# Transformer block with masked multi-head attention and top-two mixture of experts

A Trainium2 kernel in raw Bass, and a series of changes to it. Each change is traced through the code, then its result is given.

Eight batches pass through a front that normalises rows of `acc`, forms query and key stacks in DRAM, and computes values and router logits. Each batch then runs 16 attention groups: the tensor engine fills the three `bX` banks with scores and the two `bD` buffers with maxima work, the scalar engine takes `bX` with `Exp`, and the vector engine drains `bD`. Pool zeroes `slot_x`, scatters normalised rows into expert slots, splits expert weights and gathers results, while two experts run after each of four turns. Every queue is ordered by explicit semaphores: `s_x`/`s_xd` count fills and takes of `bX`, `s_d`/`s_dd` those of `bD`, and DMA semaphores rise by 16 per transfer.

## The inputs

The reference program's inputs, by name, type and shape:

~~~text
L0_attn_x: float32 [8, 512, 128]
L0_attn_wq_w: float32 [128, 128]
L0_attn_wq_b: float32 [128]
L0_attn_wk_w: float32 [128, 128]
L0_attn_wk_b: float32 [128]
L0_attn_wv_w: float32 [128, 128]
L0_attn_wv_b: float32 [128]
L0_attn_wo_w: float32 [128, 128]
L0_attn_wo_b: float32 [128]
L0_ffn_gate_w: float32 [128, 8]
L0_ffn_c_fc: float32 [8, 128, 512]
L0_ffn_fc_bias: float32 [8, 1, 512]
L0_ffn_c_proj: float32 [8, 512, 128]
L0_ffn_proj_bias: float32 [8, 1, 128]
~~~

## The kernel

This version passes the check below. Parts that the changes do not touch are left out, as marked.

~~~python
from contextlib import ExitStack
import concourse.bass as bass
from concourse import mybir
from concourse.alu_op_type import AluOpType as ALU
F32 = mybir.dt.float32
F32R = mybir.dt.float32r
I32 = mybir.dt.int32
ACT = mybir.ActivationFunctionType
AX = mybir.AxisListType
P = 128
B, T, C = 8, 512, 128
H, DH = 16, 8
E, TOPK = 8, 2
HID = 4 * C
N = B * T
CAP = int(1.25 * N * TOPK / E)
SLOTS = E * CAP
NT = N // P
TT = T // P
HC = HID // P
ST = CAP // P
SCALE = float(DH) ** -0.5
EPS = 1e-5
MASKED = -float(2 ** 100)
UH = 8
UNITS = H // UH
GROUPS = 2 * TT
GB = UNITS * GROUPS
LEAD = 8
HALVES = 2 * UNITS
QUAD = 4
STRIP = P // QUAD
ROW_MASK = 3 * DH
ROW_MAX = ROW_MASK + 1
NR_MAX, NR_EXP = ROW_MASK + 1, ROW_MASK + 3
HI, LO = (1, 0), (0, 1)
BIGSLOT = 4.0 * SLOTS
CH = [(0, 512), (512, 512), (1024, 256)]
NCH = len(CH)
KN = TOPK * NT
EXPERTS_FROM, EXPERTS_TO = 2, 6
assert 2 * (EXPERTS_TO - EXPERTS_FROM) == E
COMBINED_BY_POOL = 2
N_CONST, N_LATER = 8, 3
WR_DMAS, LOAD_DMAS, MAX_DMAS = 4, 8, 4
ZERO_DMAS = 10
D_FIRST = (LEAD + 4) * 2
D_TURN = GB * 2 + 3
D_EXPERTS = 2 * 2 * NCH
D_EXPERTS_FROM = D_FIRST + EXPERTS_FROM * D_TURN + D_TURN
class Count:
    def __init__(self, since=0):
        self.count, self.since = 0, since
    def step(self, k=1):
        self.count += k
        self.since += k
    def value(self, k=0):
        return self.count + k
def x_filled(b, g):
    n = b * GB + g
    experts_before = sum(n > (turn + 1) * GB + 3 for turn in range(EXPERTS_FROM, EXPERTS_TO))
    attn_turned = (n - 2) // GB if n >= 2 else 0
    return 1 + 4 * (n + 1) + (n + 3) // 4 + attn_turned + 2 * HC * NCH * experts_before
def maxima_taken(m):
    return x_filled(0, 4 * (m - 1)) + 1 if m else 1
BETWEEN = [("rows", 0), ("rows", 1), ("results", 0), ("rows", 2), ("results", 1), ("results", 2)]
def build(nc, x, wq, wk, wv, gate, wo, bq, bk, bv, bo, c_fc, fcb, c_proj, pjb, ident_d, prefix_d, keys_d, tail_d, out):
    with ExitStack() as ctx:
        def sb(name, shape, dt=F32):
            return ctx.enter_context(nc.sbuf_tensor(name, shape, dt))
        def ps(name, shape=(P, 512)):
            return ctx.enter_context(nc.psum_tensor(name, list(shape), F32))
        def sem(name):
            return ctx.enter_context(nc.semaphore(name))
        q_rows = nc.dram_tensor("q_rows", [B, H, ROW_MASK, T], F32, kind="Internal").ap()
        k_rows = nc.dram_tensor("k_rows", [B, H, ROW_MAX, T], F32, kind="Internal").ap()
        slot_x = nc.dram_tensor("slot_x", [SLOTS, C], F32, kind="Internal").ap()
        slot_y = nc.dram_tensor("slot_y", [SLOTS, C], F32, kind="Internal").ap()
# ... lines 79 to 91 left out
        K = [sb(f"K{u}", [P, 2, T], F32R) for u in range(UNITS)]
        Q = [sb(f"Q{u}", [P, 2, T], F32R) for u in range(UNITS)]
# ... lines 94 to 196 left out
        slot_y_v = slot_y.rearrange("(e s p) c -> e p s c", s=ST, p=P)
        def rows(t, b, k=0, n=TT):
            return t[:, bass.ds(b * TT + k, n), :]
        def wait(eng, s, value):
            if value > 0:
                eng.wait_ge(s, value)
        def each_batch(step):
            for b in range(B):
                step(b, b % 2)
        def each_turn(turn):
            for b in range(B):
                turn(b, EXPERTS_FROM <= b < EXPERTS_TO, b == B - 1)
        def gathered(b, n):
            n += (b % 4) * TOPK * TT
            return xn_all[:, n, :] if b < 4 else hid_f[:, n * C:(n + 1) * C]
        block = ctx.enter_context(nc.Block())
        @block.sync
        def _(sp):
            def load_x(b):
                sp.dma_start(rows(acc, b), rows(x_v, b)).then_inc(s_xin[b], 16)
# ... lines 217 to 229 left out
            def write_stacks(b, q):
                sp.wait_ge(s_lo, b * 2 + 2)
                for w, stack in ((0, q_rows), (1, k_rows)):
                    three = stack[b, :, 0:ROW_MASK, :].rearrange("h (c r) t -> h c (r t)", r=3)
                    sp.dma_start(three[:, :, 0:2 * T], parts[w, q].rearrange("p s t -> p (s t)")).then_inc(s_wr[b], 16)
                    sp.dma_start(three[:, :, 2 * T:3 * T], parts[w, q][:, HI[w], :]).then_inc(s_wr[b], 16)
            def load_quad(b, u, q):
                h0 = u * UH + QUAD * q
                if u == 0 and q == 0:
                    sp.wait_ge(s_wr[b], WR_DMAS * 16)
                    sp.wait_ge(s_wm[b % 2], b // 2 * 16 + 16)
                for h in range(QUAD):
                    for tile, stack, n in ((Q[u], q_rows, ROW_MASK), (K[u], k_rows, ROW_MAX)):
                        sp.dma_start(tile[STRIP * h:STRIP * h + n, q, :].bitcast(F32), stack[b, h0 + h]
                                     ).then_inc(s_load[u][q], 16)
            def max_rows(u, q, m):
                sp.wait_ge(s_xd, maxima_taken(m))
                for h in range(QUAD):
                    at = STRIP * h + ROW_MAX
                    sp.dma_start(Q[u][at:at + 2, q, :].bitcast(F32), nmT[q][2 * h:2 * h + 2, :].bitcast(F32)
                                 ).then_inc(s_nq[q], 16)
            for b in range(3):
                write_stacks(b, b % 2)
# ... lines 253 to 262 left out
            def load_rows(e):
                sp.dma_start(xe[:], slot_x_v[e]).then_inc(s_xe, 16)
            def load_experts(b):
                e = b * 2 - 2 * EXPERTS_FROM
                sp.wait_ge(s_put, KN * 16)
                load_rows(e)
                for q in range(2):
                    sp.dma_start(wfc[q][:], c_fc[e + q]).then_inc(s_w[q], 16)
                    sp.dma_start(wpj[q][:], c_pj_v[e + q]).then_inc(s_w[q], 16)
                    sp.dma_start(fcb_s[q][:], fcb[e + q]).then_inc(s_w[q], 16)
                    sp.dma_start(pjb_s[q][:], pjb[e + q].to_broadcast([P, C])).then_inc(s_w[q], 16)
            def experts(b):
                e0 = b * 2 - 2 * EXPERTS_FROM
                before = (b - EXPERTS_FROM) * (D_TURN + D_EXPERTS) + D_EXPERTS_FROM
                sp.wait_ge(s_dd, before + NCH)
                load_rows(e0 + 1)
                for q in range(2):
                    sp.wait_ge(s_dd, before + (3 + q) * NCH)
                    sp.dma_start(slot_y_v[e0 + q], ye[:]).then_inc(s_slot, 16)
            c_pj_v = c_proj.rearrange("e (h p) c -> e p h c", p=P)
            def turn(b, with_experts, last):
                m = b * HALVES + 2
                if last:
                    max_rows(1, 0, m)
                    max_rows(1, 1, m + 1)
                    return
                sp.wait_ge(s_x, x_filled(b, 3))
                load_quad(b + 1, 0, 0)
                max_rows(1, 0, m)
                sp.wait_ge(s_x, x_filled(b, 7))
                load_quad(b + 1, 0, 1)
                max_rows(1, 1, m + 1)
                sp.wait_ge(s_x, x_filled(b, 11))
                load_quad(b + 1, 1, 0)
                max_rows(0, 0, m + 2)
                if with_experts:
                    load_experts(b)
                sp.wait_ge(s_x, x_filled(b, 15))
                load_quad(b + 1, 1, 1)
                max_rows(0, 1, m + 3)
                if with_experts:
                    experts(b)
            each_turn(turn)
            for b in (*range(COMBINED_BY_POOL, B - 1), *range(COMBINED_BY_POOL), B - 1):
                if b < COMBINED_BY_POOL:
                    sp.wait_ge(s_comb_p, b + 1)
                else:
                    sp.wait_ge(s_comb, b + 1 - COMBINED_BY_POOL)
                sp.dma_start(rows(out_v, b), rows(acc, b)).then_inc(s_out, 16)
            sp.wait_ge(s_out, B * 16)
        @block.gpsimd
        def _(pool):
            for tile in (*Q, *K):
                nc.gpsimd.memset(tile[:].bitcast(F32), 1.0).then_inc(s_ones, 1)
            pool.wait_ge(s_const, N_CONST * 16)
            pool.wait_ge(s_later, N_LATER * 16)
            nc.gpsimd.memset(ones_r[:].bitcast(F32), 1.0)
            nc.gpsimd.tensor_copy(prefix_r[:], prefix[:]).then_inc(s_prefix, 1)
            def front(b, q):
                pool.wait_ge(s_xn, b + 1)
                pool.wait_ge(s_xT, b + 1)
                wait(pool, s_wm[q], b // 2 * 16)
                if b > 0:
                    add_bv(b - 1)
                nc.gpsimd.tensor_scalar(mrow[q][:], xT[q][0:1, :], 0.0, MASKED, ALU.is_equal, ALU.mult).then_inc(s_mask, 1)
                pool.wait_ge(s_mask, b + 1)
                pool.dma_start(k_rows[bass.ds(b, 1), :, ROW_MASK, :], mrow[q][:, None, :].bitcast(F32).to_broadcast([1, H, T])
                               ).then_inc(s_wm[q], 16)
            def add_bv(b):
                pool.wait_ge(s_ve, b * 2 + 2)
                nc.gpsimd.tensor_tensor(rows(v_all, b), rows(v_all, b), bv_s[:, None, :].to_broadcast([P, TT, C]), ALU.add)
            each_batch(front)
            add_bv(B - 1)
            for n in range(2):
                nc.gpsimd.memset(v_aug[n][:], 0.0).then_inc(s_fill, 1)
                pool.wait_ge(s_fill, 1 + 3 * n)
                for q in range(2):
                    va = v_aug[n][:].rearrange("p j (u r) c -> p (j u) r c", u=UNITS)
                    nc.gpsimd.memset(va[:, :, 4 * q:4 * q + 4, 16 + q], 1.0).then_inc(s_fill, 1)
            steps = [0]
            def link(ins):
                ins.then_inc(s_slots, 1)
                steps[0] += 1
                pool.wait_ge(s_slots, steps[0])
            pool.wait_ge(s_ranks, 1)
            pool.wait_ge(s_scan, 1)
            flat = [t.rearrange("p n e -> p (n e)") for t in (scan[:], total[:], rank[:], hot[:].bitcast(F32))]
            link(nc.gpsimd.tensor_tensor(flat[0], flat[0], flat[1], ALU.subtract))
# ... lines 351 to 358 left out
            link(nc.gpsimd.tensor_tensor(slot_f[:], r_at, keep[:], ALU.mult))
            link(nc.gpsimd.tensor_tensor(slot_f[:], slot_f[:], r_base, ALU.add))
            nc.gpsimd.tensor_copy(get_i[:], slot_f[:])
            link(nc.gpsimd.tensor_scalar(put_f[:], keep[:], -BIGSLOT, BIGSLOT, ALU.mult, ALU.add))
            link(nc.gpsimd.tensor_tensor(put_f[:], put_f[:], slot_f[:], ALU.add))
            pool.wait_ge(s_prob, 1)
            nc.gpsimd.tensor_tensor(wgt[:], prob[:], keep[:], ALU.mult)
            link(nc.gpsimd.tensor_copy(put_i[:], put_f[:]))
            for b in range(B):
                pool.wait_ge(s_wr[b], WR_DMAS * 16)
            per = SLOTS * C // P // ZERO_DMAS
            nc.gpsimd.memset(hid_f[:, 0:per], 0.0).then_inc(s_fill, 1)
            pool.wait_ge(s_fill, 7)
            pool.wait_ge(s_nq[0], MAX_DMAS * 16)
            for h in range(ZERO_DMAS):
                pool.dma_start(slot_x.rearrange("(p h r) c -> h p (r c)", p=P, h=ZERO_DMAS)[h], hid_f[:, 0:per]
                               ).then_inc(s_zero, 16)
                pool.wait_ge(s_zero, h * 16 + 16)
            nc.gpsimd.tensor_tensor(acc[:], acc[:], bo_s[:, None, :].to_broadcast([P, NT, C]), ALU.add).then_inc(s_bo, 1)
            pool.wait_ge(s_xn, B)
            for k in range(TOPK):
                for n in range(NT):
                    col = k * NT + n
                    pool.indirect_dma_start(slot_x, bass.IndirectOffsetOnAxis(ap=put_i[:, col:col + 1], axis=0),
                                            xn_all[:, n, :], None, bounds_check=SLOTS - 1, oob_is_err=False
                                            ).then_inc(s_put, 16)
            for b in range(EXPERTS_FROM, EXPERTS_TO):
                for q in range(2):
                    steps_before = (b * 2 - 2 * EXPERTS_FROM + q) * 2
                    pool.wait_ge(s_w[q], b * 64 - (EXPERTS_FROM - 1) * 64)
                    wide = "p (h c) -> p h c"
                    nc.gpsimd.tensor_tensor(wfc_parts[q][0][:].rearrange(wide, c=P), wfc[q][:].rearrange(wide, c=P),
                                            ones[:, None, :].to_broadcast([P, HC, P]), ALU.mult).then_inc(s_split, 1)
                    pool.wait_ge(s_split, steps_before + 1)
                    nc.gpsimd.tensor_tensor(wfc_parts[q][1][:], wfc[q][:], wfc_parts[q][0][:].bitcast(F32), ALU.subtract
                                            ).then_inc(s_split, 1)
            pool.wait_ge(s_slot, E * 16 + 16)
            for b in range(B):
                for k in range(TOPK):
                    for n in range(TT):
                        col = k * NT + b * TT + n
                        pool.indirect_dma_start(gathered(b, k * TT + n), None, slot_y,
                                                bass.IndirectOffsetOnAxis(ap=get_i[:, col:col + 1], axis=0),
                                                bounds_check=SLOTS - 1, oob_is_err=False).then_inc(s_get[b], 16)
            for b in range(B):
                pool.wait_ge(s_get[b], TOPK * TT * 16)
            for b in range(COMBINED_BY_POOL):
                got = xn_all[:, b * TOPK * TT:(b + 1) * TOPK * TT, :].rearrange("p (k n) c -> p k n c", k=TOPK)
# ... lines 407 to 411 left out
                link(nc.gpsimd.tensor_tensor(rows(acc, b), rows(acc, b), got[:, 0], ALU.add))
                nc.gpsimd.tensor_tensor(rows(acc, b), rows(acc, b), got[:, 1], ALU.add).then_inc(s_comb_p, 1)
        @block.scalar
        def _(act):
            def high(b, q):
                if b > 1:
                    act.wait_ge(s_wr[b - 2], WR_DMAS * 16)
                for w, bias in ((0, bq_s), (1, bk_s)):
                    act.wait_ge(s_qk, b * 2 + w + 1)
                    nc.scalar.activation(parts[w, q][:, HI[w], :].bitcast(F32R), bQK[w][:], ACT.Identity, bias=bias[:]
                                         ).then_inc(s_hi, 1)
            def values(b):
                for h in range(2):
                    act.wait_ge(s_vg, b * 2 + h + 1)
                    pv = bD[h][:, 0, 0:2 * (C + E)].rearrange("p (n c) -> p n c", n=2)
                    nc.scalar.copy(rows(v_all, b, 2 * h, 2), pv[:, :, 0:C])
                    nc.scalar.copy(rows(logit, b, 2 * h, 2), pv[:, :, C:C + E]).then_inc(s_ve, 1)
            def front(b, q):
                act.wait_ge(s_var, b + 1)
                if b == 0:
                    act.wait_ge(s_eps, 1)
                nc.scalar.activation(std[q][:], mv[q][:, :, 1], ACT.Sqrt, bias=eps[:]).then_inc(s_std, 1)
                if b > 0:
                    high(b - 1, 1 - q)
                    values(b - 1)
                act.wait_ge(s_tp, b + 1)
                wait(act, s_vg, (b - 1) * 2)
                wait(act, s_mask, b - 1)
                nc.scalar.copy(xT[q], bX[q][:]).then_inc(s_xT, 1)
            each_batch(front)
# ... lines 442 to 448 left out
            x = Count()
            def next_x():
                act.wait_ge(s_x, x.value(1))
                return bX[x.value() % 3]
            def taken(ins):
                ins.then_inc(s_xd, 1)
                x.step()
            def maxima(m, q):
                wait(act, s_nq[q], m // 2 * (MAX_DMAS * 16))
                taken(nc.scalar.copy(nmT[q][:], next_x()[0:8, :]))
            def group(b, g, last=False, first=False):
                n = b * GB + g
                if g % 4 == 1 and not (last and g // 4 == 3):
                    maxima(b * HALVES + g // 4 + 1, (g // 4 + 1) % 2)
                if g == 1 and not first:
                    sums(b * UNITS - 1)
                if g == GROUPS + 1:
                    sums(b * UNITS)
                if g == 3 and b < B - 1:
                    fill_v(b + 1)
                for i in range(QUAD):
                    if i == 0:
                        wait(act, s_pv, n - 1)
                    if i == 3 and g == 2 and not first:
                        take_attnT()
                    taken(nc.scalar.activation(probs[:, (g % 2) * 4 + i, :], next_x()[:], ACT.Exp, scale=SCALE))
            def take_attnT():
                taken(nc.scalar.copy(attnT[:], next_x()[:]))
            def fill_v(b):
                wait(act, s_pv, (b - 1) * GB)
                if b == 0:
                    act.wait_ge(s_fill, 6)
                va = v_aug[b % 2][:].rearrange("p j (u r) c -> p (j u) r c", u=UNITS)
                vs = rows(v_all, b).rearrange("p j (u r c) -> p (j u) r c", u=UNITS, c=DH)
                for q in range(2):
                    last = nc.scalar.copy(va[:, :, 4 * q:4 * q + 4, DH * q:DH * (q + 1)], vs[:, :, 4 * q:4 * q + 4, :])
                last.then_inc(s_vaug, 1)
            def sums(unit):
                act.wait_ge(s_pv, (unit + 1) * GROUPS)
                nc.scalar.copy(pv_s[:], bPV[:]).then_inc(s_pvo, 1)
            def experts(b):
                before = (b - EXPERTS_FROM) * (D_TURN + D_EXPERTS) + D_EXPERTS_FROM
                for q in range(2):
                    e = b * 2 - 2 * EXPERTS_FROM + q
                    for c, (c0, w) in enumerate(CH):
                        at = NCH + BETWEEN.index(("rows", c)) if q else c
                        act.wait_ge(s_d, before + at + 1)
                        nc.scalar.copy(xeT[0][:, c0:c0 + w], bD[(before + at) % 2][:, 0, 0:w]).then_inc(s_xhi, 1)
                    for hc in range(HC):
                        for c, (c0, w) in enumerate(CH):
                            taken(nc.scalar.activation(hid[:, hc, c0:c0 + w], next_x()[:, 0:w], ACT.Gelu,
                                                       bias=fcb_s[q][:, hc:hc + 1]))
# ... lines 501 to 504 left out
            def turn(b, with_experts, last):
                for g in range(4, GB):
                    group(b, g, last)
                if last:
                    sums(b * UNITS + 1)
                    take_attnT()
                    return
                for g in range(4):
                    group(b + 1, g)
                if with_experts:
                    experts(b)
            each_turn(turn)
        @block.vector
        def _(dve):
            chain = [0]
            def link(ins):
                ins.then_inc(s_chain, 1)
                chain[0] += 1
                dve.wait_ge(s_chain, chain[0])
            F = 2
            def moments(b, q):
                dve.wait_ge(s_xin[b], 16)
                for k in range(TT):
                    last = nc.vector.bn_stats(stats[q][:, k, :], rows(acc, b, k, 1).rearrange("p n c -> p (n c)"))
                last.then_inc(s_chain, 1)
                dve.wait_ge(s_chain, b * F + 1 if b == 0 else b * F)
                for k in range(TT):
                    last = nc.vector.bn_aggr(mv[q][:, k, :], stats[q][:, k, :])
                last.then_inc(s_var, 1)
            def norm(b, q):
                dve.wait_ge(s_std, b + 1)
                nc.vector.reciprocal(rstd[q][:], std[q][:]).then_inc(s_chain, 1)
                dve.wait_ge(s_chain, (b + 1) * F if b == B - 1 else (b + 1) * F + 1)
                for k in range(TT):
                    last = nc.vector.tensor_scalar(rows(xn_all, b, k, 1).rearrange("p n c -> p (n c)"),
                                                   rows(acc, b, k, 1).rearrange("p n c -> p (n c)"),
                                                   mv[q][:, k, 0:1], rstd[q][:, k:k + 1], ALU.subtract, ALU.mult)
                last.then_inc(s_xn, 1)
            def late(b, q):
                for w, bias in ((0, bq_s), (1, bk_s)):
                    dve.wait_ge(s_hi, b * 2 + w + 1)
                    nc.vector.scalar_tensor_tensor(out=parts[w, q][:, LO[w], :].bitcast(F32R), in0=bQK[w][:], scalar=bias[:],
                                                   in1=parts[w, q][:, HI[w], :], op0=ALU.add, op1=ALU.subtract).then_inc(s_lo, 1)
            def front(b, q):
                if b < B - 1:
                    moments(b + 1, 1 - q)
                norm(b, q)
                if b > 0:
                    late(b - 1, 1 - q)
            nc.vector.memset(eps[:], EPS).then_inc(s_eps, 1)
            nc.vector.memset(ones[:], 1.0).then_inc(s_slot, 16)
            moments(0, 0)
            each_batch(front)
# ... lines 558 to 564 left out
            for k in range(TOPK):
# ... lines 566 to 572 left out
                else:
                    link(ins)
                    link(nc.vector.scalar_tensor_tensor(out=lg, in0=hot_k[:, k].bitcast(F32), scalar=MASKED, in1=lg, op0=ALU.mult,
                                                        op1=ALU.add))
            nc.vector.tensor_tensor(gap[:], top[:, 1, :], top[:, 0, :], ALU.subtract).then_inc(s_gap, 1)
            d = Count()
            own = Count()
            own.step(chain[0])
            def chained(ins):
                ins.then_inc(s_chain, 1)
                own.step()
                dve.wait_ge(s_chain, own.value())
            def bank():
                return bD[d.value() % 2]
            def take():
                dve.wait_ge(s_d, d.value(1))
            def scores_max(s):
                q, k = (s // TT) % 2, s % TT
                for pair in range(2):
                    take()
                    nc.vector.tensor_reduce(nmax[q][:, k, 2 * pair:2 * pair + 2], bank()[:], AX.X, ALU.max, negate=True
                                            ).then_inc(s_dd, 1)
                    d.step()
                if k == TT - 1:
                    dve.wait_ge(s_dd, d.value())
                    chained(nc.vector.tensor_copy(nmhl[q][:, :, :, 0], nmax[q][:]))
                    nc.vector.tensor_tensor(nmhl[q][:, :, :, 1], nmax[q][:], nmhl[q][:, :, :, 0].bitcast(F32), ALU.subtract
                                            ).then_inc(s_nm, 1)
            def normalise(u):
                take()
                src = bank()[:, 0, :].rearrange("p (k c) -> p k c", c=P)
                sums = bank()[:, 0, :].rearrange("p (kg c) -> p kg c", c=32)[:, :, 2 * DH:2 * DH + 2]
                chained(nc.vector.reciprocal(rsum[:].rearrange("p k g q -> p (k g) q"), sums))
                for q in range(2):
                    o = attn[:, :, u * 64 + q * 32:u * 64 + (q + 1) * 32].rearrange("p k (g c) -> p k g c", c=DH)
                    i0 = src.rearrange("p k (g c) -> p k g c", c=32)[:, :, :, DH * q:DH * (q + 1)]
                    last = nc.vector.tensor_tensor(o, i0, rsum[:, :, :, q:q + 1].to_broadcast([P, TT, 4, DH]), ALU.mult)
                last.then_inc(s_dd, 1)
                d.step()
            def take_out(b):
                dve.wait_ge(s_bo, 1)
                take()
                nc.vector.tensor_tensor(rows(acc, b), bank()[:, 0, :].rearrange("p (k c) -> p k c", c=C), rows(acc, b), ALU.add
                                        ).then_inc(s_dd, 1)
                d.step()
            def experts(b):
                def rows_in(e, c):
                    c0, w = CH[c]
                    dve.wait_ge(s_xhi, e * NCH + c + 1)
                    nc.vector.tensor_tensor(xeT[1][:, c0:c0 + w], bank()[:, 0, 0:w], xeT[0][:, c0:c0 + w].bitcast(F32),
                                        ALU.subtract).then_inc(s_dd, 1)
                    d.step()
                def results(e, q, c):
                    if c == 0:
                        dve.wait_ge(s_slot, e * 16 + 16)
                    take()
                    c0, w = CH[c]
                    k0, nk = c0 // P, w // P
                    nc.vector.tensor_tensor(ye[:, k0:k0 + nk, :], bank()[:, 0, 0:w].rearrange("p (k c) -> p k c", c=C),
                                            pjb_s[q][:, None, :].to_broadcast([P, nk, C]), ALU.add).then_inc(s_dd, 1)
                    d.step()
                e0 = b * 2 - 2 * EXPERTS_FROM
                for c in range(NCH):
                    rows_in(e0, c)
                for kind, c in BETWEEN:
                    if kind == "rows":
                        rows_in(e0 + 1, c)
                    else:
                        results(e0, 0, c)
                for c in range(NCH):
                    results(e0 + 1, 1, c)
            def combine(b):
                dve.wait_ge(s_get[b], TOPK * TT * 16)
                for k in range(TOPK):
                    for n in range(TT):
                        t, col = b * TT + n, k * NT + b * TT + n
                        last = nc.vector.scalar_tensor_tensor(out=acc[:, t, :], in0=gathered(b, k * TT + n),
                                                              scalar=wgt[:, col:col + 1], in1=acc[:, t, :], op0=ALU.mult,
                                                              op1=ALU.add)
                    if k == 0:
                        chained(last)
                last.then_inc(s_comb, 1)
            def group(b, g, last=False, first=False):
                if not last or g + LEAD < GB:
                    scores_max((g + LEAD) % UH)
                if g == 1 and not first:
                    normalise(1)
                if g == 3 and not first:
                    take_out(b - 1)
                if g == GROUPS + 1:
                    normalise(0)
            scores_max(0)
            dve.wait_ge(s_gexp, 1)
            chained(nc.vector.tensor_scalar(kmax[:], gap[:], 1.0, None, ALU.add))
            chained(nc.vector.reciprocal(prob[:, 0:NT], kmax[:]))
            nc.vector.tensor_tensor(prob[:, NT:KN], prob[:, 0:NT], gap[:], ALU.mult).then_inc(s_prob, 1)
            dve.wait_ge(s_ranks, 1)
            for e in range(E):
                last = nc.vector.tensor_tensor_scan(scan[:, :, e], ones[:, 0:KN], total[:, :, e], 0.0, ALU.mult, ALU.add)
            last.then_inc(s_scan, 1)
            for s in range(1, LEAD):
                scores_max(s)
            for g in range(4):
                group(0, g, first=True)
            def turn(b, with_experts, last):
                for g in range(4, GB):
                    group(b, g, last)
                    if last and g >= GB - 4:
                        combine(g - GB + 4 + COMBINED_BY_POOL)
                if last:
                    normalise(1)
                    combine(B - 2)
                    take_out(b)
                    dve.wait_ge(s_dd, d.value())
                    combine(B - 1)
                    return
                for g in range(4):
                    group(b + 1, g)
                if with_experts:
                    experts(b)
            each_turn(turn)
        @block.tensor
        def _(pe):
            def products(b, q):
                pe.wait_ge(s_xT, b + 1)
                pe.wait_ge(s_const, N_CONST * 16)
                for w, weights in ((0, wq_s), (1, wk_s)):
                    wait(pe, s_lo, b * 2 - 1 + w)
                    nc.tensor.matmul(bQK[w][:], weights[:], xT[q], start=True, stop=True).then_inc(s_qk, 1)
                for h in range(2):
                    wait(pe, s_ve, b * 2 - 1 + h)
                    for n in range(2):
                        k = 2 * h + n
# ... lines 706 to 708 left out
            def front(b, q):
                if b > 0:
                    products(b - 1, 1 - q)
                pe.wait_ge(s_xn, b + 1)
                wait(pe, s_xT, b - 1)
                for k in range(TT):
                    last = nc.tensor.transpose(bX[q][:, k * P:(k + 1) * P], rows(xn_all, b, k, 1).rearrange("p n c -> p (n c)"),
                                               ident[:])
                last.then_inc(s_tp, 1)
# ... lines 718 to 721 left out
            def free():
                wait(pe, s_dd, d.value(-1))
                return bD[d.value() % 2]
            def done(ins):
                ins.then_inc(s_d, 1)
                d.step()
            def strip(tile, q, h, rows_used, cols=slice(0, T)):
                return tile[STRIP * h:STRIP * h + rows_used, q, cols]
            x = Count()
            def next_x():
                wait(pe, s_xd, x.value(-2))
                return bX[x.value() % 3]
            def filled(ins):
                ins.then_inc(s_x, 1)
                x.step()
            def scores_for_max(b, u, s, pair):
                q, k = s // TT, s % TT
                if k == 0 and pair == 0:
                    pe.wait_ge(s_load[u][q], b * (LOAD_DMAS * 16) + LOAD_DMAS * 16)
                to = free()
                for n in range(2):
                    h = 2 * pair + n
                    rows_used = slice(STRIP * h, STRIP * h + NR_MAX)
                    last = nc.tensor.matmul(to[:, n, :], Q[u][rows_used, q, k * P:(k + 1) * P], K[u][rows_used, q, :],
                                            start=True, stop=True)
                done(last)
            def maxima(m, q):
                pe.wait_ge(s_nm, m + 1)
                to = next_x()
                for k in range(TT):
                    last = nc.tensor.transpose(to[0:8, k * P:(k + 1) * P],
                                               nmhl[q][:, k, :, :].rearrange("p h s -> p (h s)").bitcast(F32), ident[:])
                filled(last)
            def scores(b, g, h):
                u, q, j = g // GROUPS, (g % GROUPS) // 4, g % 4
                if j == 0 and h == 0:
                    pe.wait_ge(s_nq[q], (b * UNITS + u) * (MAX_DMAS * 16) + MAX_DMAS * 16)
                rows_used = slice(STRIP * h, STRIP * h + NR_EXP)
                filled(nc.tensor.matmul(next_x()[:], K[u][rows_used, q, j * P:(j + 1) * P], Q[u][rows_used, q, :],
                                        start=True, stop=True))
                if h == QUAD - 1:
                    exp_done[b * GB + g] = x.value()
            exp_done = {}
            def with_v(b, g):
                u, q, j = g // GROUPS, (g % GROUPS) // 4, g % 4
                pe.wait_ge(s_xd, exp_done[b * GB + g])
                if g == 0:
                    pe.wait_ge(s_vaug, b + 1)
                if g % GROUPS == 0:
                    wait(pe, s_pvo, b * UNITS + u)
                for h in range(QUAD):
                    last = nc.tensor.matmul(bPV[32 * h:32 * h + 32, :], v_aug[b % 2][:, j, u * UH + QUAD * q + h, :],
                                            probs[:, (g % 2) * 4 + h, :], start=(g % GROUPS == 0),
                                            stop=(g % GROUPS == GROUPS - 1))
                last.then_inc(s_pv, 1)
            def turned(src, to, n=TT):
                for k in range(n):
                    last = nc.tensor.transpose(to[:, k * P:(k + 1) * P], src(k), ident[:])
                return last
            def output_sums(b, u):
                pe.wait_ge(s_pvo, b * UNITS + u + 1)
                done(turned(lambda k: pv_s[:, k * P:(k + 1) * P], free()[:, 0, :]))
            def project(x_since):
                pe.wait_ge(s_xd, x.value(-x_since))
                to = free()
                for k in range(TT):
                    last = nc.tensor.matmul(to[:, 0, k * P:(k + 1) * P], attnT[:, k * P:(k + 1) * P], wo_s[:], start=True,
                                            stop=True)
                done(last)
            def attn_turned(since=2):
                pe.wait_ge(s_dd, d.value(-since))
                filled(turned(lambda k: attn[:, k, :], next_x()))
            def group(b, g, last=False, first=False):
                def ahead(pair):
                    head = g + LEAD
                    if head < GB:
                        scores_for_max(b, head // UH, head % UH, pair)
                    elif not last:
                        scores_for_max(b + 1, 0, head - GB, pair)
                if g % 4 == 1 and not (last and g // 4 == 3):
                    maxima(b * HALVES + g // 4 + 1, (g // 4 + 1) % 2)
                scores(b, g, 0)
                ahead(0)
                scores(b, g, 1)
                ahead(1)
                scores(b, g, 2)
                if g > 0:
                    with_v(b, g - 1)
                elif not first:
                    with_v(b - 1, GB - 1)
                if g == 1 and not first:
                    output_sums(b - 1, 1)
                if g == 2 and not first:
                    attn_turned()
                if g == 3 and not first:
                    project(4)
                if g == GROUPS + 1:
                    output_sums(b, 0)
                scores(b, g, 3)
            def experts(b):
                def rows_in(e, c):
                    pe.wait_ge(s_xe, e * 16 + 16)
                    c0, w = CH[c]
                    done(turned(lambda k: xe[:, c0 // P + k, :], free()[:, 0, :], w // P))
                    return d.value()
                def up(e, q, chunks):
                    pe.wait_ge(s_split, e * 2 + 2)
                    for hc in range(HC):
                        for c, (c0, w) in enumerate(CH):
                            if hc == 0:
                                pe.wait_ge(s_xhi, e * NCH + c + 1)
                            hi, lo = (t[:, hc * P:(hc + 1) * P] for t in wfc_parts[q])
                            to = next_x()[:, 0:w]
                            nc.tensor.matmul(to, lo, xeT[0][:, c0:c0 + w], start=True, stop=False)
                            nc.tensor.matmul(to, hi, xeT[0][:, c0:c0 + w], start=False, stop=False)
                            if hc == 0:
                                pe.wait_ge(s_dd, chunks[c])
                            filled(nc.tensor.matmul(to, hi, xeT[1][:, c0:c0 + w], start=False, stop=True))
                            gelu_done[c] = x.value()
                gelu_done = [0] * NCH
                def down(e, q, c):
                    c0, w = CH[c]
                    pe.wait_ge(s_xd, gelu_done[c])
                    to = free()
                    for k in range(w // P):
                        for hc in range(HC):
                            last = nc.tensor.matmul(to[:, 0, k * P:(k + 1) * P], hid[:, hc, c0 + k * P:c0 + (k + 1) * P],
                                                    wpj[q][:, hc, :], start=(hc == 0), stop=(hc == HC - 1))
                    done(last)
                e0 = b * 2 - 2 * EXPERTS_FROM
                chunks = [rows_in(e0, c) for c in range(NCH)]
                up(e0, 0, chunks)
                chunks = []
                for kind, c in BETWEEN:
                    if kind == "rows":
                        chunks.append(rows_in(e0 + 1, c))
                    else:
                        down(e0, 0, c)
                up(e0 + 1, 1, chunks)
                for c in range(NCH):
                    down(e0 + 1, 1, c)
            pe.wait_ge(s_ve, 2 * B)
            for pair in range(2):
                scores_for_max(0, 0, 0, pair)
            pe.wait_ge(s_prefix, 1)
            pe.wait_ge(s_xT, B)
            pe.wait_ge(s_hot, 1)
            pe.wait_ge(s_lo, 2 * B)
            hot_f = hot[:].rearrange("p n e -> p (n e)")
            nc.tensor.matmul(bX[1][:], prefix_r[:], hot_f, start=True, stop=True)
            nc.tensor.matmul(bPV[:], ones_r[:], hot_f, start=True, stop=True).then_inc(s_rank, 1)
            def keep_clock(n):
                for _ in range(n):
                    nc.tensor.matmul(bPV[:], ones_r[:], hot_f, start=True, stop=True)
# ... lines 876 to 887 left out
            def turn(b, with_experts, last):
                for g in range(4, GB):
                    group(b, g, last)
                if last:
                    with_v(b, GB - 1)
                    output_sums(b, 1)
                    attn_turned(0)
                    project(0)
                    return
                for g in range(4):
                    group(b + 1, g)
                if with_experts:
                    experts(b)
            each_turn(turn)
def kernel(L0_attn_x, L0_attn_wq_w, L0_attn_wq_b, L0_attn_wk_w, L0_attn_wk_b, L0_attn_wv_w, L0_attn_wv_b, L0_attn_wo_w,
# ... lines 903 to 906 left out
    def turned(w):
        return np.ascontiguousarray(np.asarray(w).T)
# ... lines 909 to 913 left out
    ins = {
# ... lines 915 to 924 left out
        "keys": np.tile(keys, (P, 1)),
# ... lines 926 to 929 left out
    for name, a in ins.items():
        a = np.ascontiguousarray(a)
        arrays[f"in_{name}"] = a
        args.append(nc.dram_tensor(f"in_{name}", a.shape, mybir.dt.from_np(a.dtype), kind="ExternalInput").ap())
    out = nc.dram_tensor("out_0", [N, C], F32, kind="ExternalOutput").ap()
# ... lines 935 to 938 left out
~~~

## The check

Each version is built for the chip and then run in the instruction-level simulator with its race detector on. The run must end, and the outputs must be finite and agree with the reference within bounds. A version can fail by a data race (a PSUM bank conflict among them), a semaphore race, a deadlock, NaN or inf, wrong values, a read of memory that it has not written, or a refusal by the build. The simulator fills memory that was never written with NaN and refuses most reads of bytes that still belong to an earlier tile.

## Change 1, to the kernel above

~~~diff
--- before.py
+++ after.py
@@ -368,17 +368,17 @@
                 pool.wait_ge(s_wr[b], WR_DMAS * 16)
             per = SLOTS * C // P // ZERO_DMAS
             nc.gpsimd.memset(hid_f[:, 0:per], 0.0).then_inc(s_fill, 1)
+            pool.wait_ge(s_xn, B)
+            nc.gpsimd.tensor_tensor(acc[:], acc[:], bo_s[:, None, :].to_broadcast([P, NT, C]), ALU.add).then_inc(s_bo, 1)
             pool.wait_ge(s_fill, 7)
-            pool.wait_ge(s_nq[0], MAX_DMAS * 16)
             for h in range(ZERO_DMAS):
                 pool.dma_start(slot_x.rearrange("(p h r) c -> h p (r c)", p=P, h=ZERO_DMAS)[h], hid_f[:, 0:per]
                                ).then_inc(s_zero, 16)
                 pool.wait_ge(s_zero, h * 16 + 16)
-            nc.gpsimd.tensor_tensor(acc[:], acc[:], bo_s[:, None, :].to_broadcast([P, NT, C]), ALU.add).then_inc(s_bo, 1)
-            pool.wait_ge(s_xn, B)
             for k in range(TOPK):
                 for n in range(NT):
                     col = k * NT + n
+                    wait(pool, s_put, col * 16)
                     pool.indirect_dma_start(slot_x, bass.IndirectOffsetOnAxis(ap=put_i[:, col:col + 1], axis=0),
                                             xn_all[:, n, :], None, bounds_check=SLOTS - 1, oob_is_err=False
                                             ).then_inc(s_put, 16)
~~~

The Pool queue now adds `bo_s` into `acc` before zeroing `slot_x`, no longer waits on `s_nq[0]`, and waits on `s_put` before each scatter after the first. Two things are to be checked: whether `acc` is no longer read by `moments` or `norm` when the add writes it, and whether the zeroing from `hid_f` is ordered against every other access of `hid_f` and `slot_x` without the `s_nq[0]` wait.

`norm(b)` reads `acc`, and its last `tensor_scalar` carries `last.then_inc(s_xn, 1)`. It waits on `s_std`, which follows `s_var` from `bn_aggr`, which follows the `s_chain` count of `bn_stats`; so `moments(b)` is over too. Eight batches give 8, and the add stands behind `pool.wait_ge(s_xn, B)`. The next writer, `take_out`, starts with `dve.wait_ge(s_bo, 1)`. The moved wait is already met, since Pool has passed `s_scan`, raised after the whole front loop.

`s_fill` is 6 after the `v_aug` memsets and 7 after that of `hid_f`, so `pool.wait_ge(s_fill, 7)` orders the first zeroing DMA. Ten DMAs are each awaited, up to `s_zero` 160, before any scatter. `load_rows` reads `slot_x` behind `s_put` at 64 * 16 = 1024. The GELU writes to `hid` need those rows through `s_xe`, and `gathered` writes wait on `s_slot`.

`s_nq[0]` counts copies from `nmT` into `Q`, which touch neither buffer. The added wait asks for `col * 16` after `col` scatters, so it is always reachable.

Verdict: it passes the check.

Result: the version passed the check.

## Change 2, to the kernel above

~~~diff
--- before.py
+++ after.py
@@ -824,7 +824,8 @@
                     c0, w = CH[c]
                     done(turned(lambda k: xe[:, c0 // P + k, :], free()[:, 0, :], w // P))
                     return d.value()
-                def up(e, q, chunks):
+                def up(e, chunks):
+                    q = e % 2
                     pe.wait_ge(s_split, e * 2 + 2)
                     for hc in range(HC):
                         for c, (c0, w) in enumerate(CH):
@@ -839,27 +840,27 @@
                             filled(nc.tensor.matmul(to, hi, xeT[1][:, c0:c0 + w], start=False, stop=True))
                             gelu_done[c] = x.value()
                 gelu_done = [0] * NCH
-                def down(e, q, c):
+                def down(e, c):
                     c0, w = CH[c]
                     pe.wait_ge(s_xd, gelu_done[c])
                     to = free()
                     for k in range(w // P):
                         for hc in range(HC):
                             last = nc.tensor.matmul(to[:, 0, k * P:(k + 1) * P], hid[:, hc, c0 + k * P:c0 + (k + 1) * P],
-                                                    wpj[q][:, hc, :], start=(hc == 0), stop=(hc == HC - 1))
+                                                    wpj[e % 2][:, hc, :], start=(hc == 0), stop=(hc == HC - 1))
                     done(last)
-                e0 = b * 2 - 2 * EXPERTS_FROM
-                chunks = [rows_in(e0, c) for c in range(NCH)]
-                up(e0, 0, chunks)
-                chunks = []
-                for kind, c in BETWEEN:
-                    if kind == "rows":
-                        chunks.append(rows_in(e0 + 1, c))
-                    else:
-                        down(e0, 0, c)
-                up(e0 + 1, 1, chunks)
+                chunks = [rows_in(0, c) for c in range(NCH)]
+                for e in range(E - 1):
+                    up(e, chunks)
+                    chunks = []
+                    for kind, c in BETWEEN:
+                        if kind == "rows":
+                            chunks.append(rows_in(e + 1, c))
+                        else:
+                            down(e, c)
+                up(E - 1, chunks)
                 for c in range(NCH):
-                    down(e0 + 1, 1, c)
+                    down(E - 1, c)
             pe.wait_ge(s_ve, 2 * B)
             for pair in range(2):
                 scores_for_max(0, 0, 0, pair)
~~~

In the tensor block, `up` and `down` derive the weight slot from `e`, and `experts` runs `up` and `down` over `range(E)` rather than over a pair starting at `e0`. Two things are to be checked: whether each `experts` call fills as many `bD` and `bX` banks as the vector and scalar blocks drain, and whether its `s_xe` and `s_split` waits can be met when reached.

Each call on the tensor queue now fills `bD` 3 + 7 * 6 + 3 = 48 times and `bX` 8 * 12 = 96 times. The vector block drains 12 and the scalar block 24, so the counts no longer agree. A wait is met before that surplus is.

The first call, at `b = 2`, starts with `s_d` at 129 and `s_x` at 225. `up` for experts 0 and 1 finds `s_split` at 2 and 4, and the queue reaches `s_d` 138 and `s_x` 249. Next is `rows_in(2, 0)`, whose `pe.wait_ge(s_xe, e * 16 + 16)` asks for 48; two `load_rows` have given 32.

`load_rows(2)` belongs to `load_experts(3)`, behind `experts(2)` on the sync queue. That waits for `s_dd` 129 + 12 = 141. The vector engine has given 138, and its `take()` for expert 1's results needs `s_d` 139, which only the parked tensor queue raises. The circle is closed. The scalar engine therefore waits for `s_x` 250, and Pool for `s_w[0]` 128 with 64 delivered.

Verdict: it deadlocks.

Result: the version deadlocked.

~~~text
DeadlockException: Deadlock detected!
simulate(): machine quiescent with 33 timeline(s) still parked — deadlock:
  core 0 I-1001: parked on SemWait { wait: SyncWait { sync_type: semaphore, id: 161, ant_name: Some("s_w0"), wait_mode: sem_ge_imm, wait_value: Some(128), wait_reg: None }, receive_overhead_ns: 35 }
  core 0 I-1003: parked on DeviceAcquire { device: Engine { engine: Pool, component: WAIT_STAGE }, role: OTHER, parts: DeviceParts { mask: 65535, mode: 0 } }
  core 0 I-1005: parked on DeviceAcquire { device: Engine { engine: Pool, component: WAIT_STAGE }, role: OTHER, parts: DeviceParts { mask: 65535, mode: 0 } }
  core 0 I-1007: parked on DeviceAcquire { device: Engine { engine: Pool, component: WAIT_STAGE }, role: OTHER, parts: DeviceParts { mask: 65535, mode: 0 } }
[cut]
~~~

## Change 3, to the kernel above

~~~diff
--- before.py
+++ after.py
@@ -62,7 +62,7 @@
     attn_turned = (n - 2) // GB if n >= 2 else 0
     return 1 + 4 * (n + 1) + (n + 3) // 4 + attn_turned + 2 * HC * NCH * experts_before
 def maxima_taken(m):
-    return x_filled(0, 4 * (m - 1)) + 1 if m else 1
+    return x_filled(0, 4 * (m - 1)) + 3 if m else 1
 BETWEEN = [("rows", 0), ("rows", 1), ("results", 0), ("rows", 2), ("results", 1), ("results", 2)]
 def build(nc, x, wq, wk, wv, gate, wo, bq, bk, bv, bo, c_fc, fcb, c_proj, pjb, ident_d, prefix_d, keys_d, tail_d, out):
     with ExitStack() as ctx:
~~~

For nonzero `m`, `maxima_taken` returns a value two higher, so `max_rows` waits for a later count of `s_xd` before copying `nmT` into `Q`. Two things are to be checked: whether `s_xd` can reach that count without any `scores` that waits on this copy's `s_nq`, and whether the count still covers the scalar copy into `nmT[q]` that `max_rows` reads.

Let F be `x_filled(0, 4 * (m - 1))`, the fills through group 4(m-1). In the following group the tensor queue makes `maxima` fill F+1, `scores(b, g, 0)` F+2 and `scores(b, g, 1)` F+3. The `s_nq` wait stands under `if j == 0 and h == 0:`; this group has `j` 1. Copy m is first awaited three groups later. For m = 2, F is 22 and the count is 25, reached in group 5, while `s_nq[0]` 128 is awaited in group 8. The `ahead(0)` in between has `k` 1 and skips its `s_load` wait. The scalar wait `wait(act, s_pv, n - 1)` needs only `with_v` work issued in the preceding group. So the count is reached without copy m.

The scalar `group` calls `maxima` ahead of its four `Exp` steps, so the copy into `nmT[q]` is take F+1. ScalarE is strict FIFO, and F+3 lies beyond it. The next overwrite, `maxima` m+2, waits for `s_nq[q]` at `m // 2 * (MAX_DMAS * 16)`, evaluated for m+2, which counts copy m's four DMAs. The read is bracketed on both sides.

Verdict: it passes the check.

Result: the version passed the check.

## Change 4, to the kernel above

~~~diff
--- before.py
+++ after.py
@@ -368,30 +368,38 @@
                 pool.wait_ge(s_wr[b], WR_DMAS * 16)
             per = SLOTS * C // P // ZERO_DMAS
             nc.gpsimd.memset(hid_f[:, 0:per], 0.0).then_inc(s_fill, 1)
+            pool.wait_ge(s_xn, B)
+            nc.gpsimd.tensor_tensor(acc[:], acc[:], bo_s[:, None, :].to_broadcast([P, NT, C]), ALU.add).then_inc(s_bo, 1)
             pool.wait_ge(s_fill, 7)
-            pool.wait_ge(s_nq[0], MAX_DMAS * 16)
             for h in range(ZERO_DMAS):
                 pool.dma_start(slot_x.rearrange("(p h r) c -> h p (r c)", p=P, h=ZERO_DMAS)[h], hid_f[:, 0:per]
                                ).then_inc(s_zero, 16)
                 pool.wait_ge(s_zero, h * 16 + 16)
-            nc.gpsimd.tensor_tensor(acc[:], acc[:], bo_s[:, None, :].to_broadcast([P, NT, C]), ALU.add).then_inc(s_bo, 1)
-            pool.wait_ge(s_xn, B)
             for k in range(TOPK):
                 for n in range(NT):
                     col = k * NT + n
                     pool.indirect_dma_start(slot_x, bass.IndirectOffsetOnAxis(ap=put_i[:, col:col + 1], axis=0),
                                             xn_all[:, n, :], None, bounds_check=SLOTS - 1, oob_is_err=False
                                             ).then_inc(s_put, 16)
-            for b in range(EXPERTS_FROM, EXPERTS_TO):
-                for q in range(2):
-                    steps_before = (b * 2 - 2 * EXPERTS_FROM + q) * 2
-                    pool.wait_ge(s_w[q], b * 64 - (EXPERTS_FROM - 1) * 64)
-                    wide = "p (h c) -> p h c"
-                    nc.gpsimd.tensor_tensor(wfc_parts[q][0][:].rearrange(wide, c=P), wfc[q][:].rearrange(wide, c=P),
-                                            ones[:, None, :].to_broadcast([P, HC, P]), ALU.mult).then_inc(s_split, 1)
-                    pool.wait_ge(s_split, steps_before + 1)
-                    nc.gpsimd.tensor_tensor(wfc_parts[q][1][:], wfc[q][:], wfc_parts[q][0][:].bitcast(F32), ALU.subtract
-                                            ).then_inc(s_split, 1)
+            for e in range(E):
+                q = e % 2
+                pool.wait_ge(s_w[q], e // 2 * 64 + 64)
+                wide = "p (h c) -> p h c"
+                nc.gpsimd.tensor_tensor(wfc_parts[q][0][:].rearrange(wide, c=P), wfc[q][:].rearrange(wide, c=P),
+                                        ones[:, None, :].to_broadcast([P, HC, P]), ALU.mult).then_inc(s_split, 1)
+                pool.wait_ge(s_split, e * 2 + 1)
+                nc.gpsimd.tensor_tensor(wfc_parts[q][1][:], wfc[q][:], wfc_parts[q][0][:].bitcast(F32), ALU.subtract
+                                        ).then_inc(s_split, 1)
+            def combine(b):
+                pool.wait_ge(s_get[b], TOPK * TT * 16)
+                got = xn_all[:, b * TOPK * TT:(b + 1) * TOPK * TT, :].rearrange("p (k n) c -> p k n c", k=TOPK)
+                weights = wgt[:].rearrange("p (k n) -> p k n", k=TOPK)[:, :, b * TT:(b + 1) * TT]
+                for k in range(TOPK):
+                    last = nc.gpsimd.tensor_tensor(got[:, k], got[:, k],
+                                                   weights[:, k, :, None].to_broadcast([P, TT, C]), ALU.mult)
+                link(last)
+                link(nc.gpsimd.tensor_tensor(rows(acc, b), rows(acc, b), got[:, 0], ALU.add))
+                nc.gpsimd.tensor_tensor(rows(acc, b), rows(acc, b), got[:, 1], ALU.add).then_inc(s_comb_p, 1)
             pool.wait_ge(s_slot, E * 16 + 16)
             for b in range(B):
                 for k in range(TOPK):
~~~

The Pool queue adds `bo_s` into `acc` before zeroing `slot_x`, drops its `s_nq[0]` wait, indexes the weight split by `e`, and defines a `combine` function. Two things are to be checked: whether the `acc` add and the `slot_x` zeroing are ordered against all other users without that wait, and whether each `e` waits for the `s_w` and `s_split` counts of its own weights.

`acc` is read in the front by `bn_stats` and by `norm`, whose last instruction per batch raises `s_xn`. `norm` depends on its batch's statistics through `s_var` and `s_std`, so `s_xn` 8 means both readers are done; the add waits for it. `take_out` waits for `s_bo` before touching `acc`. For `slot_x`, the `hid_f` memset brings `s_fill` from 6 to 7, the ten zeroing DMAs are awaited one by one, and only then do scatters start. `load_rows` stands behind all 64, `s_put` 1024, and the GELU writes to `hid` follow from those rows. The dropped `s_nq[0]` counted DMAs from `nmT` to `Q`, which share neither buffer.

`load_experts` issues four DMAs per `q`, 64 on `s_w[q]`. Expert `e` is load number `e // 2` of its slot, and `e // 2 * 64 + 64` runs 64, 128, 192, 256. Each expert adds two to `s_split`, so `e * 2 + 1` is its own first product, and `up` waits for `e * 2 + 2`.

`combine` on Pool is only defined; the printed loop over `COMBINED_BY_POOL` still emits that work.

Verdict: it passes the check.

Result: the version passed the check.
